# A change to a kernel

A Trainium2 kernel in raw Bass for eight cores. Each change is traced through the code before it is run; then its result is given, and at the end why.

## The inputs

From the reference program:

~~~python
kernel_name = 'mk_seq_postln_d1_jaxref_1024_8173a2'
def setup_inputs(seed: int = 0):
    np.random.seed(seed)
    _w = jnp.asarray
    def _L0_attn_setup():
        import jax, jax.numpy as jnp
        import numpy as np
        B, S, D_IN = (2, 2048, 1024)
        H, D_HEAD = (16, 64)
        key = jax.random.key(seed)
        k1, k2, k3 = jax.random.split(key, 3)
        x = jax.random.normal(k1, (B, S, D_IN), dtype=jnp.float32)
        kernel = jax.random.normal(k2, (3, H, D_IN, D_HEAD), dtype=jnp.float32) * np.float32(np.sqrt(2.0 / D_IN))
        WO = jax.random.normal(k3, (1, H * D_HEAD, D_IN), dtype=jnp.float32) * np.float32(np.sqrt(2.0 / (H * D_HEAD)))
        return {'x': x, 'kernel': kernel, 'WO': WO}
    _L0_attn_in = _L0_attn_setup()
    def _L0_ffn_setup():
        import jax, jax.numpy as jnp
        import numpy as np
        DIM = 1024
        def _reference_tuple_inner(x, W_r, W_k, W_v, mu_r, mu_k):
            B, T, C = x.shape
            x_prev = jnp.concatenate([jnp.zeros((B, 1, C), x.dtype), x[:, :-1, :]], axis=1)
            xr = mu_r * x + (1.0 - mu_r) * x_prev
            xk = mu_k * x + (1.0 - mu_k) * x_prev
            r = jax.nn.sigmoid(jnp.einsum('btc,dc->btd', xr, W_r))
            k = jnp.einsum('btc,dc->btd', xk, W_k)
            k_act = jnp.square(jax.nn.relu(k))
            out = r * jnp.einsum('btc,dc->btd', k_act, W_v)
            new_state = x[:, -1, :]
            return (out, new_state)
        key = jax.random.key(seed)
        ks = jax.random.split(key, 6)
        B, T, C = (8, 2048, DIM)
        x = jax.random.normal(ks[0], (B, T, C), dtype=jnp.float32)
        s = 1.0 / np.sqrt(C)
        W_r = jax.random.uniform(ks[1], (C, C), jnp.float32, -s, s)
        W_k = jax.random.uniform(ks[2], (C, C), jnp.float32, -s, s)
        W_v = jax.random.uniform(ks[3], (C, C), jnp.float32, -s, s)
        mu_r = jax.random.uniform(ks[4], (C,), jnp.float32)
        mu_k = jax.random.uniform(ks[5], (C,), jnp.float32)
        return {'x': x, 'W_r': W_r, 'W_k': W_k, 'W_v': W_v, 'mu_r': mu_r, 'mu_k': mu_k}
    _L0_ffn_in = _L0_ffn_setup()
    _d = {
        "L0_attn_x": _L0_attn_in["x"],
        "L0_attn_kernel": _L0_attn_in["kernel"],
        "L0_attn_WO": _L0_attn_in["WO"],
        "L0_ffn_W_r": _L0_ffn_in["W_r"],
        "L0_ffn_W_k": _L0_ffn_in["W_k"],
        "L0_ffn_W_v": _L0_ffn_in["W_v"],
        "L0_ffn_mu_r": _L0_ffn_in["mu_r"],
        "L0_ffn_mu_k": _L0_ffn_in["mu_k"],
    }
    _x0 = _d["L0_attn_x"]
    _d["L0_attn_x"] = jax.random.normal(jax.random.fold_in(jax.random.key(seed), 1), (16, 2048, 1024), dtype=_x0.dtype)
    del _x0
    return _d
~~~

## The kernel

This version passes the check below. Parts that the changes do not touch are left out, as marked.

~~~python
import contextlib
import numpy as np
import ml_dtypes
import concourse.bass as bass
import concourse.mybir as mybir
from concourse.bass_utils import run_bass_kernel_spmd
F32 = mybir.dt.float32
BF16 = mybir.dt.bfloat16
AF = mybir.ActivationFunctionType
ALU = mybir.AluOpType
D = 1024
S = 2048
NSEQ = 2
NCH = 8
QT = 512
NT = S // QT
NU = NSEQ * NT
NHP = 8
NKT = S // 128
NB = 64
JB = 8
NR = 12
VW = 128
YW = QT + 4
SCALE = 1.0 / 65536.0
EPS = 1e-5
WK, WV, WQ, WO, FR, FK, FV = range(7)
WEIGHT = {"K": WK, "V": WV, "Q": WQ, "WO": WO, "R": FR, "FK": FK, "FV": FV}
GROUPS = ("K", "V", "Q", "WO", "R", "FK", "FV", "ST")
SPLIT = (0, 1, 4, 5, 6, 7)
FULL = 2
def span(h):
    return (0, QT) if h == FULL else (h * 256, h * 256 + 256)
def parts_of(grp):
    kind = grp[0]
    if kind == "K":
        return [(kind, 2 * grp[2] + grp[4], grp[1])]
    if kind == "V":
        return [(kind, 2 * grp[2], grp[1]), (kind, 2 * grp[2] + 1, grp[1])]
    if kind == "ST":
        return []
    return [(kind, grp[2], grp[1], grp[3] if len(grp) > 3 else FULL)]
# ... lines 43 to 64 left out
        for kind in ("R", "FK", "FV"):
            out += [(kind, u, oc, FULL) for oc in range(8)]
    return out + [("ST", u, 1, 0, FULL), ("ST", u, 1, 1, FULL)]
def halves_of(grp):
    _, u, oc, h = grp
    return (FULL,) if u not in SPLIT else (0, 1) if h == FULL else (h,)
def pieces(h):
    return 8 if h == FULL else 4
def plan():
    order = []
    now = {"pe": 0.0, "act": 0.0, "dve": 0.0}
    at = {}
    part, bank_of = {}, {}
    bank, banks_used = [0.0, 0.0], [0]
    later = []
    side, chain = [], []
    def dve(ready, cost):
        now["dve"] = max(now["dve"], ready + 0.1) + cost
        return now["dve"]
    def act(ready, cost):
        now["act"] = max(now["act"], ready + 0.1) + cost
        return now["act"]
    def weight(grp):
        return 0.5 if grp[0] == "V" or len(grp) > 3 and grp[0] != "V" and grp[-1] != FULL and grp[0] != "K" else 1.0
    def quarter(s, q):
        if s == 0 and q == 0:
            out = []
            for tb in range(4):
                out += [("K", s, q, tb, 0), ("K", s, q, tb, 1)]
                if tb == 0:
                    out += [("Q", 0, 0), ("Q", 0, 1)]
                out += [("V", s, q, tb, tt) for tt in range(4)]
            return out
        return [("K", s, q, tb, i) for i in range(2) for tb in range(4)] + [
            ("V", s, q, tb, tt) for tb in range(4) for tt in range(4)]
    def ready(grp):
        kind = grp[0]
        if kind in ("K", "V"):
            _, s, q, tb, i = grp
            if s == 0:
                return max(27.0 if kind == "V" else 0.0, 17.0 if tb == 0 else 27.0 + 10 * tb) if q == 0 else 0.0
            need = [("P", NT - 1, (2 * q + 1) * JB + JB - 1), ("X", 1, tb)]
        elif kind == "Q":
            _, u, oc = grp
            if u == 0:
                return 22.0
            need = [("S", u - 1, oc * JB + JB - 1)]
            if u >= NT:
                need.append(("X", 1, u - NT))
        elif kind == "WO":
            need = [("NM", grp[1], NHP - 1), ("XF", grp[1], grp[2] // 2)]
        elif kind == "ST":
            need = [("WO" if grp[2] == 0 else "FV", grp[1], 7, grp[4])]
        elif kind in ("R", "FK"):
            need = [("MX", grp[1], kind, x, pieces(x) - 1) for x in halves_of(grp)]
        else:
            need = [("FK", grp[1], 7, x) for x in halves_of(grp)] + [
                ("MX", grp[1], "R", x, pieces(x) - 1) for x in ((0, 1) if grp[1] in SPLIT else (FULL,))]
        if any(x not in at for x in need):
            return None
        return max(at[x] for x in need)
    def out_of(tok):
        _, u, w, h, i = tok
        if w == 1 and (h != FULL or i % 2):
            p = i // 2 if h == FULL else i
            order.append(("OUT", u, h, p))
            for x in ([p - 1] if p else []) + ([p] if p == 3 else []):
                if u < NU - 1:
                    order.append(("XF", u + 1, x))
                    at["XF", u + 1, x] = now["dve"] + 8.0 + 3.0 * (p == x)
    def flush(force=None):
        again = True
        while again and later:
            again = False
            for i, (tok, need, cost) in enumerate(later):
                if any(x not in at for x in need):
                    continue
                r = max(at[x] for x in need)
                if tok == force or r <= now["pe"] and now["dve"] <= now["pe"]:
                    later.pop(i)
                    order.append(tok)
                    at[tok] = dve(r, cost)
                    if tok[0] == "AP":
                        out_of(tok)
                    again = True
                    break
    def norm(u, w, h):
        order.append(("LN", u, w, h))
        short = 1.0 if h == FULL else 0.6
        at["var", u, w, h] = dve(now["pe"], 2.3 * short)
        for b in (0, 1):
            if h == FULL or b == bank_of["ST", u, w, 0, h]:
# ... lines 157 to 164 left out
    def piece(queue):
        grp = queue[0]
        kind, u = grp[0], grp[1]
# ... lines 168 to 195 left out
        else:
# ... lines 197 to 201 left out
            now["dve"] += cost * (1.0 if short == 1 or kind == "V" else 0.65)
            at[grp] = now["dve"]
            if u == NU - 1 and kind in ("WO", "FV") and grp[2] % 2:
                order.append(("SQ", u, 0 if kind == "WO" else 1, grp[2] - 1, grp[3]))
                at[grp] = act(now["dve"], 1.3)
        if grp == ("Q", NT - 1, 7):
            order.append(("X", 1, NT - 1))
            at["X", 1, NT - 1] = now["pe"] + 13
        flush()
    def begun(queue):
        return bool(queue) and (0 < part.get(queue[0], 0) or queue[0][0] == "ST" and queue[0][3] == 1)
    def there(queue):
        if not queue:
            return False
        r = ready(queue[0])
        return r is not None and r <= now["pe"]
    def until(goal):
        while goal not in at:
            if any(tok == goal and all(x in at for x in need) for tok, need, _ in later):
                flush(goal)
                continue
            for queue in (chain, side):
                if begun(queue):
                    break
            else:
                queue = side if goal in side else chain
                if not queue or ready(queue[0]) is None:
                    flush(next(tok for tok, need, _ in later if all(x in at for x in need)))
                    continue
            piece(queue)
    waiting = []
    def product():
        u, b = waiting.pop(0)
        hp, j = divmod(b, JB)
        if j == 0:
            now["pe"] = max(now["pe"], at.get("pv", 0.0))
        now["pe"] = max(now["pe"], at["exp", u, b]) + 0.75
        order.append(("P", u, b))
        at["P", u, b] = now["pe"]
        if j == JB - 1:
            if hp:
                until(("NM", u, hp - 1))
            elif u:
                until(("NM", u - 1, 7))
            order.append(("N", u, hp))
            at["pv"] = dve(now["pe"], 0.7)
            at["rec", u, hp] = act(now["pe"], 1.0) + 5.5
            need = [("rec", u, hp)]
            if u:
                need.append(("WO", u - 1, 7, 1 if u - 1 in SPLIT else FULL))
            later.append((("NM", u, hp), need, 0.7))
    order += [("init",)] + [("WARM", i) for i in range(24)]
    for p in range(4):
        order.append(("XF", 0, p))
        at["XF", 0, p] = 0.0
    side += quarter(0, 0) + [("Q", 0, oc) for oc in (2, 3)]
    for q in (1, 2, 3):
        side += quarter(0, q)
        if q < 3:
            side += [("Q", 0, oc) for oc in (2 * q + 2, 2 * q + 3)]
    for u in range(NU):
        s, t = divmod(u, NT)
        nq = [("Q", u + 1, oc) for oc in range(8)] if u < NU - 1 else []
        if u == 3:
            for x in range(NT - 1):
                order.append(("X", 1, x))
                at["X", 1, x] = now["pe"] + 12 * (x + 1)
            side += quarter(1, 0) + nq[0:2] + quarter(1, 1) + nq[2:]
        elif u == 4:
# ... lines 271 to 273 left out
        for b in range(NB):
            hp, j = divmod(b, JB)
            if j == 0:
                until(("Q", u, hp))
            if t == 0 and j % 2 == 0:
                until(("K", s, hp // 2, j // 2, hp % 2))
                until(("V", s, hp // 2, j // 2, 3))
            heavy = sum(8 * weight(x) for x in side if x[0] in "KV")
            quota = 8.0 if heavy else 7.0 if chain and chain[0][0] == "WO" else 4.0
            pace = heavy / (NB - b)
            done = 0.0
            end = at["exp", waiting[0][0], waiting[0][1]] if waiting else now["pe"]
            while True:
                flush()
                early = now["pe"] < end - 0.4
                if begun(chain):
                    queue = chain
# ... lines 291 to 308 left out
            if waiting:
                product()
            waiting.append((u, b))
            if b == 0 and u:
                chain += chain_of(u - 1)
# ... lines 314 to 329 left out
def ordinals(order):
    seen, n = {}, {}
    for tok in order:
        seen[tok[0]] = seen.get(tok[0], 0) + 1
        n[tok] = seen[tok[0]]
    return n
def banks(order):
    place, before, had = {}, {}, [None, None]
    turn = 0
    for tok in order:
        if tok[0] == "mm" and tok[2] == 0:
            grp = tok[1]
            if grp[0] == "ST" and grp[3] == 1 and grp[4] != FULL:
                place[grp], before[grp] = place[grp[:3] + (0, grp[4])], None
            else:
                place[grp], before[grp] = turn % 2, had[turn % 2]
                turn += 1
            had[place[grp]] = grp
    return place, before
def weight_loads(order):
    first, last, end = {}, {}, {}
    for i, tok in enumerate(order):
        if tok[0] == "mm":
            for key in parts_of(tok[1]):
                first.setdefault(key, (i, tok[1]))
                last[key] = tok[1]
                end[key] = i
    loads, holds, seen = {}, [None] * NR, set()
    for key, (begin, grp) in first.items():
        if key in loads:
            continue
        keys = parts_of(grp)
        keys = [x for x in keys if x not in loads]
        slots = sorted(sorted(range(NR), key=lambda i: end[holds[i]] if holds[i] else i - NR)[:len(keys)])
        for key, slot in zip(keys, slots):
            old = holds[slot]
            assert old is None or end[old] < begin
            holds[slot] = key
            loads[key] = (slot, old, last[old] if old else None, key[:2] not in seen, grp)
            seen.add(key[:2])
    return loads
def build_nc():
    nc = bass.Bass("TRN2", target_bir_lowering=False, dynamic_dma_scratch_size=8192)
    xT = nc.dram_tensor("xT", [NSEQ, D, S], F32, kind="ExternalInput")
    wts = nc.dram_tensor("wts", [7, 8, 128, 1024], F32, kind="ExternalInput")
    mus = nc.dram_tensor("mus", [128, 18], F32, kind="ExternalInput")
    outT = nc.dram_tensor("outT", [NSEQ, D, S], F32, kind="ExternalOutput")
    wsc = nc.dram_tensor("wsc", [7, 8, 128, 1024], BF16, kind="Internal")
    rsc = nc.dram_tensor("rsc", [2, 4, 256], F32, kind="Internal")
    order = plan()
    n = ordinals(order)
    place, before = banks(order)
    loads = weight_loads(order)
    room, begins = {}, {}
    from_input, from_copy = {}, {}
    for key, (slot, old, after, fresh, grp) in loads.items():
        room.setdefault(after, []).append(key)
        begins.setdefault(grp, []).append(key)
        from_input[key] = (from_input[old] if old else 0) + fresh
        from_copy[key] = (from_copy[old] if old else 0) + (not fresh)
    with contextlib.ExitStack() as ctx:
        sbt = lambda name, shape, dt: ctx.enter_context(nc.sbuf_tensor(name, shape, dt))
        pst = lambda name, shape: ctx.enter_context(nc.psum_tensor(name, shape, F32))
        sem = lambda name: ctx.enter_context(nc.semaphore(name))
        KTB = sbt("ktb", [128, NHP * S], BF16)
        VTB = sbt("vtb", [128, NKT * NHP * VW], BF16)
        XTB = sbt("xtb", [128, NT * NCH * QT], BF16)
        WR = sbt("wr", [128, NR * 1024], BF16)
        QTB = sbt("qtb", [128, NCH * QT], BF16)
        PB = sbt("pb", [128, 2 * 2048], BF16)
        ABA = sbt("aba", [128, NCH * QT], BF16)
        XKA = sbt("xka", [128, NCH * QT], BF16)
        XRA = sbt("xra", [128, NCH * QT], BF16)
        RG = sbt("rg", [128, NCH * QT], BF16)
        Y1 = sbt("y1", [128, NCH * YW], F32)
        SA = [sbt("sa0", [128, QT], F32), sbt("sa1", [128, QT], F32)]
        SB = [sbt("sb0", [128, QT], F32), sbt("sb1", [128, QT], F32)]
        TA = [sbt("ta0", [128, QT], F32), sbt("ta1", [128, QT], F32)]
        DN = [sbt("dn0", [128, QT], F32), sbt("dn1", [128, QT], F32)]
        LD = sbt("ld", [128, 256], F32)
        RC = [sbt("rc0", [128, 256], F32), sbt("rc1", [128, 256], F32)]
        SF = sbt("sf", [128, QT], F32)
        REST = sbt("rest", [128, 16], F32)
        SG = sbt("sg", [128, QT], F32)
        LNM = sbt("lnm", [128, QT], F32)
        RST = sbt("rst", [128, QT], F32)
        ONES = sbt("ones", [128, 128], BF16)
        ONE = sbt("one", [128, 32], BF16)
        MUS = sbt("musb", [128, 18], F32)
        SQ = [pst("psa", [128, 1024]), pst("psb", [128, 1024])]
        PV = pst("pspv", [128, 512])
        DS = pst("psds", [128, 512])
        BANK = [pst("psg0", [128, 512]), pst("psg1", [128, 512])]
        mus_in = sem("mus_in")
        x_in = [sem(f"x_in{t}") for t in range(NT)]
        xf_in = [sem(f"xf_in{p}") for p in range(4)]
        y_out = [sem(f"y_out{p}") for p in range(4)]
        wts_in = [sem(f"wts_in{i}") for i in range(NR)]
        wsc_in = [sem(f"wsc_in{i}") for i in range(NR)]
        wsc_out = [sem(f"wsc_out{i}") for i in range(NR)]
        rec_out = [sem("rec_out0"), sem("rec_out1")]
        dn_in = [sem("dn_in0"), sem("dn_in1")]
        mm_done = {kind: sem(f"{kind}_mm") for kind in GROUPS}
        S_mm, P_mm = sem("S_mm"), sem("P_mm")
        exp_done, R_ev, R_done = sem("exp_done"), sem("R_ev"), sem("R_done")
        ds_ev, rec_done, rstd_done, a_step = sem("ds_ev"), sem("rec_done"), sem("rstd_done"), sem("a_step")
        sq_done, scaled_done = sem("sq_done"), sem("scaled_done")
        const_set = sem("const_set")
        K_ev, V_ev, Q_ev, WO_ev = sem("K_ev"), sem("V_ev"), sem("Q_ev"), sem("WO_ev")
        FK_ev, kact_done, FV_ev = sem("FK_ev"), sem("kact_done"), sem("FV_ev")
        mean_ev, var_ev = sem("mean_ev"), sem("var_ev")
        pv_ev, norm_done = sem("pv_ev"), sem("norm_done")
        ysq_done, y2sq_done, apply_done = sem("ysq_done"), sem("y2sq_done"), sem("apply_done")
        mix_done, y2_done, v_step = sem("mix_done"), sem("y2_done"), sem("v_step")
        def ch(buf, k, c0=0, c1=QT):
            return buf[:, k * QT + c0:k * QT + c1]
        def y1c(j, c0=0, c1=QT, shift=0):
            return Y1[:, j * YW + 4 + c0 - shift:j * YW + 4 + c1 - shift]
        def ch2(buf, k, c0, c1):
            return bass.AP(buf, k * QT + c0, [[NCH * QT, 128], [QT, 2], [1, c1 - c0]])
        def y1c2(j, c0, c1, shift=0):
            return bass.AP(Y1, j * YW + 4 + c0 - shift, [[NCH * YW, 128], [YW, 2], [1, c1 - c0]])
        def twice(buf, c0, c1):
            return bass.AP(buf, c0, [[QT, 128], [0, 2], [1, c1 - c0]])
        def both(buf, w):
            return bass.AP(buf, 0, [[QT, 128], [w, 2], [1, w]])
        def k_act(u, oc, c0=0, c1=QT):
            return ch(XTB if u in SPLIT else XRA, oc, c0, c1)
        def freed(tok):
            kind = tok[0]
            if kind == "ST":
                return (mean_ev if tok[3] == 0 else var_ev), n["LN", tok[1], tok[2], tok[4]]
            ev = {"K": K_ev, "V": V_ev, "Q": Q_ev, "WO": WO_ev, "R": R_ev, "FK": FK_ev, "FV": FV_ev}
            return ev[kind], n[tok]
        with nc.Block() as block:
            @block.tensor
            def _(pe):
                def mm(out, lhsT, rhs, start, stop, tp=None):
                    return pe.matmul(out, lhsT, rhs, start=start, stop=stop, tile_position=tp,
                                     skip_group_check=True)
                def mm4(out, lhsT, rhs, start, stop):
                    for c in range(4):
                        last = mm(out[32 * c:32 * c + 32], lhsT[:, 32 * c:32 * c + 32], rhs, start, stop, (0, 32 * c))
                    return last
                for tok in order:
                    kind = tok[0]
                    if kind == "mm":
# ... lines 477 to 490 left out
                        wb = [loads[key][0] * 1024 for key in parts_of(grp)]
                        if kind == "K" or kind == "V":
                            _, s, q, tb, i = grp
                            if k0 == 0:
                                pe.wait_ge(x_in[tb], 16 * (s + 1))
                            for k in range(k0, k1):
# ... lines 497 to 500 left out
                                else:
                                    w = bass.AP(WR, wb[0] + k * 128, [[NR * 1024, 128], [wb[1] - wb[0], 2], [1, 128]])
                                    last = mm4(out[:, 0:256], XTB[:, x + i * 128:x + (i + 1) * 128], w,
                                              k == 0, k == 7)
# ... lines 505 to 515 left out
                            o0 = 256 if h != FULL and x else 0
                            for k in range(k0, k1):
                                last = mm4(out[:, o0:o0 + c1 - c0], ONES[:, :], ch(XKA if x else RG, k, c0, c1),
                                          k == 0, k == 7)
                        else:
                            u, oc = grp[1], grp[2]
                            h = FULL if kind == "Q" else grp[3]
                            c0, c1 = span(h)
                            if k0 == 0:
                                if kind == "Q":
                                    pe.wait_ge(x_in[u % NT], 16 * (u // NT + 1))
                                elif kind == "WO" and oc == 0:
                                    pe.wait_ge(norm_done, n["NM", u, NHP - 1])
                                elif kind in ("R", "FK") and oc == 0:
                                    for x in halves_of(grp):
                                        pe.wait_ge(mix_done, n["MX", u, kind, x, pieces(x) - 1])
                                elif kind == "FV" and oc == 0:
                                    pe.wait_ge(kact_done, n["FK", u, 7, halves_of(grp)[-1]])
                            for k in range(k0, k1):
                                if kind == "Q":
                                    src = XTB[:, ((u % NT) * NCH + k) * QT:((u % NT) * NCH + k + 1) * QT]
                                elif kind == "FV":
                                    src = k_act(u, k, c0, c1)
                                else:
                                    src = ch({"WO": ABA, "R": XRA, "FK": XKA}[kind], k, c0, c1)
                                last = mm4(out[:, 0:c1 - c0], WR[:, wb[0] + k * 128:wb[0] + (k + 1) * 128], src,
                                          k == 0, k == 7)
                        if k1 == 8:
                            last.then_inc(mm_done[kind], 1)
                    elif kind == "WARM":
                        if n[tok] == 1:
                            pe.wait_ge(const_set, 1)
                        mm4(SQ[1][:, 0:512], ONES[:, :], bass.AP(ONES, 0, [[128, 128], [0, 4], [1, 128]]), True, True)
                    elif kind == "S":
                        _, u, b = tok
                        s, t = divmod(u, NT)
                        hp, j = divmod(b, JB)
                        if j == 0:
                            pe.wait_ge(Q_ev, n["Q", u, hp])
# ... lines 555 to 564 left out
                    elif kind == "P":
# ... lines 566 to 578 left out
                        for e in range(2):
                            kt = 2 * j + e
                            for c in range(4):
                                v = (kt * NHP + hp) * VW + 32 * c
                                w = pb + 1024 * e + 512 * (c // 2)
                                mm(PV[32 * c:32 * c + 32, :], VTB[:, v:v + 32], PB[:, w:w + 512],
# ... lines 585 to 595 left out
            def _(act):
                step = 0
                act.wait_ge(mus_in, 16)
                for tok in order:
# ... lines 600 to 603 left out
                        if g > 2:
                            act.wait_ge(P_mm, g - 2)
                        for e in range(2):
                            act.wait_ge(S_mm, 2 * (g - 1) + e + 1)
                            act.activation(PB[:, pb + 1024 * e:pb + 1024 * (e + 1)], SQ[e][:, :], AF.Exp,
                                           scale=SCALE).then_inc(exp_done, 1)
                    elif kind == "N":
                        act.wait_ge(P_mm, n["P", tok[1], tok[2] * JB + JB - 1])
                        if n[tok] > 1:
                            act.wait_ge(rec_done, n[tok] - 1)
                        act.activation(LD[:, :], DS[:, 0:256], AF.Ln).then_inc(ds_ev, 1)
                        if n[tok] > 2:
                            act.wait_ge(rec_out[n[tok] % 2], 16 * ((n[tok] - 1) // 2))
                        act.wait_ge(ds_ev, n[tok])
                        act.activation(RC[n[tok] % 2][:, :], LD[:, :], AF.Exp, scale=-1.0).then_inc(rec_done, 1)
                    elif kind == "LN":
                        _, u, w, h = tok
                        c0, c1 = span(h)
                        act.wait_ge(var_ev, n[tok])
                        act.activation(RST[:, c0:c1], RST[:, c0:c1], AF.Ln, bias=MUS[:, 16:17]).then_inc(a_step, 1)
                        step += 1
                        act.wait_ge(a_step, step)
                        act.activation(RST[:, c0:c1], RST[:, c0:c1], AF.Exp, scale=-0.5).then_inc(rstd_done, 1)
                    elif kind == "R":
                        _, u, oc, h = tok
# ... lines 629 to 650 left out
                    elif kind == "MX" and tok[1] == NU - 1:
                        _, u, to, h, i = tok
                        c0, c1 = span(h)
                        act.wait_ge(apply_done, n["AP", u, 0, h, i])
                        act.wait_ge(mix_done, n[tok] - 2)
                        for e in range(2):
                            j = 2 * i + e
                            col = j + (8 if to == "FK" else 0)
                            inst = act.activation(SB[n[tok] % 2][:, e * 256:e * 256 + 256], y1c(j, c0, c1), AF.Copy,
                                                  scale=MUS[:, col:col + 1])
                        inst.then_inc(scaled_done, 1)
            @block.vector
            def _(dve):
                steps = [0]
                def own(inst):
                    steps[0] += 1
                    inst.then_inc(v_step, 1)
                    return steps[0]
                def settle(at=None):
                    dve.wait_ge(v_step, steps[0] if at is None else at)
                last_mix = {tok[1]: tok for tok in order if tok[0] == "MX"}
                own(dve.memset(Y1[:, 0:4], 0.0))
# ... lines 673 to 679 left out
                def squares(oc, h, done):
                    c0, c1 = span(h)
                    if h == FULL:
                        rg, xka, y = ch(RG, oc), ch(XKA, oc), y1c(oc)
                    else:
                        rg, xka, y = ch2(RG, oc - 1, c0, c1), ch2(XKA, oc - 1, c0, c1), y1c2(oc - 1, c0, c1)
                    own(dve.tensor_copy(rg, y))
                    settle()
                    dve.tensor_tensor(xka, rg, rg, ALU.mult).then_inc(done, 1 if h == FULL else 2)
                for tok in order:
                    kind = tok[0]
                    if kind == "K":
# ... lines 692 to 694 left out
                        if s:
                            dve.wait_ge(S_mm, 2 * n["S", NT - 1, hp * JB + JB - 1])
                        dve.tensor_copy(KTB[:, hp * S + tb * QT: hp * S + (tb + 1) * QT],
                                        BANK[place[tok]][:, :]).then_inc(K_ev, 1)
                    elif kind == "V":
                        _, s, q, tb, tt = tok
                        dve.wait_ge(mm_done["V"], n[tok])
                        if s:
                            dve.wait_ge(P_mm, n["P", NT - 1, (2 * q + 1) * JB + JB - 1])
                        elif tok == ("V", 0, 0, 0, 0):
                            dve.wait_ge(const_set, 1)
                        c = ((tb * 4 + tt) * NHP + 2 * q) * VW
                        src = BANK[place[tok]]
                        dve.tensor_copy(VTB[:, c:c + 256], src[:, 0:256]).then_inc(V_ev, 1)
                    elif kind == "Q":
                        _, u, oc = tok
                        dve.wait_ge(mm_done["Q"], n[tok])
                        if u:
                            dve.wait_ge(S_mm, 2 * n["S", u - 1, oc * JB + JB - 1])
                        dve.tensor_copy(ch(QTB, oc), BANK[place[tok]][:, :]).then_inc(Q_ev, 1)
                    elif kind == "N":
                        _, u, hp = tok
                        i = n[tok] % 2
                        dve.wait_ge(P_mm, n["P", u, hp * JB + JB - 1])
                        if n[tok] > 2:
                            dve.wait_ge(norm_done, n[tok] - 2)
                        dve.tensor_copy(TA[i][:, :], PV[:, :]).then_inc(pv_ev, 1)
                    elif kind == "NM":
                        _, u, hp = tok
                        g = n["N", u, hp]
                        dve.wait_ge(dn_in[g % 2], 16 * ((g + 1) // 2))
                        dve.wait_ge(pv_ev, g)
                        if u:
                            dve.wait_ge(mm_done["WO"], n["WO", u - 1, 7, 1 if u - 1 in SPLIT else FULL])
                        dve.tensor_tensor(ABA[:, hp * QT:(hp + 1) * QT], TA[g % 2][:, :], DN[g % 2][:, :],
                                          ALU.mult).then_inc(norm_done, 1)
                    elif kind == "WO":
                        _, u, oc, h = tok
                        c0, c1 = span(h)
                        dve.wait_ge(mm_done["WO"], n[tok])
                        if oc % 2 == 0 and h != 1:
                            dve.wait_ge(xf_in[oc // 2], 16 * (u + 1))
                        dve.tensor_tensor(y1c(oc, c0, c1), BANK[place[tok]][:, 0:c1 - c0], y1c(oc, c0, c1),
                                          ALU.add).then_inc(WO_ev, 1)
                        if u < NU - 1 and (oc % 2 or h == FULL):
                            dve.wait_ge(WO_ev, n[tok])
                            squares(oc, h, ysq_done)
                    elif kind == "LN":
# ... lines 743 to 748 left out
                        dve.wait_ge(mean_ev, n[tok])
                        own(dve.tensor_tensor(RST[:, c0:c1], LNM[:, c0:c1], LNM[:, c0:c1], ALU.mult))
                        settle()
                        dve.scalar_tensor_tensor(RST[:, c0:c1], RST[:, c0:c1], -1.0,
                                                 BANK[sq][:, o0:o0 + c1 - c0], ALU.mult, ALU.add).then_inc(var_ev, 1)
                    elif kind == "AP":
                        _, u, w, h, i = tok
                        c0, c1 = span(h)
# ... lines 757 to 767 left out
                        settle()
                        dve.tensor_tensor(y, sa, rstd, ALU.mult).then_inc(apply_done, 1)
                    elif kind == "MX":
                        _, u, to, h, i = tok
# ... lines 772 to 777 left out
                        if u < NU - 1:
                            dve.wait_ge(apply_done, n["AP", u, 0, h, i])
                            if n[tok] > 2:
                                dve.wait_ge(mix_done, n[tok] - 2)
# ... lines 782 to 799 left out
                        if tok == last_mix.get(u):
                            own(inst)
                            settle()
                            inst = dve.tensor_copy(
                                bass.AP(Y1, 3, [[NCH * YW, 128], [YW, 8], [1, 1]]),
                                bass.AP(Y1, QT + 3, [[NCH * YW, 128], [YW, 8], [1, 1]]))
                        inst.then_inc(mix_done, 1)
                    elif kind == "FK":
                        _, u, oc, h = tok
# ... lines 809 to 817 left out
                        dve.wait_ge(FK_ev, n[tok])
                        dve.tensor_tensor(k_act(u, oc, c0, c1), tmp, tmp, ALU.mult).then_inc(kact_done, 1)
                    elif kind == "FV":
                        _, u, oc, h = tok
# ... lines 822 to 830 left out
                        dve.tensor_tensor(SF[:, 0:w], ch(RG, oc, c0, c1), BANK[place[tok]][:, 0:w],
                                          ALU.mult).then_inc(FV_ev, 1)
                        dve.wait_ge(FV_ev, n[tok])
                        dve.tensor_tensor(y1c(oc, c0, c1), SF[:, 0:w], y1c(oc, c0, c1), ALU.add).then_inc(y2_done, 1)
                        if u < NU - 1 and (oc % 2 or h == FULL):
                            dve.wait_ge(y2_done, n[tok])
                            squares(oc, h, y2sq_done)
            @block.sync
            def _(sp):
                def load(key):
                    slot, old, after, fresh, _ = loads[key]
                    sp.wait_ge(mm_done[old[0]], n[after])
                    if loads[old][3]:
                        sp.wait_ge(wsc_out[slot], 16 * from_input[old])
                    sp.dma_start(WR[:, slot * 1024:(slot + 1) * 1024],
                                 wsc[WEIGHT[key[0]], key[1], :, :]).then_inc(wsc_in[slot], 16)
                def keep(key):
                    slot = loads[key][0]
                    sp.wait_ge(wts_in[slot], 16 * from_input[key])
                    sp.dma_start(wsc[WEIGHT[key[0]], key[1], :, :],
                                 WR[:, slot * 1024:(slot + 1) * 1024]).then_inc(wsc_out[slot], 16)
                    stored[key[:2]] = (slot, 16 * from_input[key])
                def put(u, hp):
                    g = n["N", u, hp]
                    sp.wait_ge(rec_done, g)
                    if g > 2:
                        sp.wait_ge(dn_in[g % 2], 16 * ((g - 1) // 2))
                    sp.dma_start(rsc[g % 2, :, :], bass.AP(RC[g % 2], 0, [[32 * 256, 4], [1, 256]])).then_inc(
                        rec_out[g % 2], 16)
                def spread(u, hp):
                    g = n["N", u, hp]
                    sp.wait_ge(rec_out[g % 2], 16 * ((g + 1) // 2))
                    if g > 2:
                        sp.wait_ge(norm_done, g - 2)
                    sp.dma_start(DN[g % 2][:, :], bass.AP(rsc, (g % 2) * 1024, [[512, 2], [0, 64], [1, 512]])).then_inc(
                        dn_in[g % 2], 16)
                def reload(key):
                    slot, value = stored[key[:2]]
                    sp.wait_ge(wsc_out[slot], value)
                    load(key)
                stored, held, early = {}, [], []
                taken = set()
                sp.dma_start(MUS[:, :], mus[:, :]).then_inc(mus_in, 16)
                for tok in order:
                    if tok[0] == "N":
                        held.append((tok[1], tok[2]))
                    elif held and (tok[0] == "S" or tok == ("NM",) + held[0]):
                        if held[0] not in taken:
                            put(*held[0])
                            taken.add(held[0])
                        if tok[0] == "NM" or tok[2] % JB == 2:
                            spread(*held.pop(0))
                    if tok[0] == "mm" and tok[2] == 0:
                        for key in begins.get(tok[1], []):
                            if loads[key][3]:
                                keep(key)
                                for again in [x for x in early if x[:2] == key[:2]]:
                                    early.remove(again)
                                    reload(again)
                    for key in room.get(tok, []):
                        if not loads[key][3]:
                            if key[:2] in stored:
                                reload(key)
                            else:
                                early.append(key)
            @block.gpsimd
            def _(pool):
                def x_tile(s, t):
                    return bass.AP(xT, s * D * S + t * QT, [[S, 128], [128 * S, 8], [1, QT]])
                def load_x(s, t):
                    if s:
                        pool.wait_ge(mm_done["K"], n["K", 0, 3, t, 1])
                        pool.wait_ge(mm_done["V"], n["V", 0, 3, t, 3])
                        pool.wait_ge(mm_done["Q"], n["Q", t, 7])
                        if t == 0:
                            pool.wait_ge(mm_done["FV"], n["FV", 1, 7, FULL])
                    pool.dma_start(bass.AP(XTB, t * NCH * QT, [[NT * NCH * QT, 128], [QT, 8], [1, QT]]),
                                   x_tile(s, t)).then_inc(x_in[t], 16)
                def load_w(key):
                    slot, old, after, fresh, _ = loads[key]
                    if old is not None:
                        pool.wait_ge(mm_done[old[0]], n[after])
                        if loads[old][3]:
                            pool.wait_ge(wsc_out[slot], 16 * from_input[old])
                    pool.dma_start(WR[:, slot * 1024:(slot + 1) * 1024],
                                   wts[WEIGHT[key[0]], key[1], :, :]).then_inc(wts_in[slot], 16)
                first = room[None]
                load_w(first[0])
                load_x(0, 0)
                for key in first[1:]:
                    load_w(key)
                for t in range(1, NT):
                    load_x(0, t)
                for tok in order:
                    kind = tok[0]
                    if kind == "X":
                        load_x(tok[1], tok[2])
                    elif kind == "XF":
                        _, u, p = tok
                        s, t = divmod(u, NT)
                        if u:
                            pool.wait_ge(y_out[p], 16 * u)
                        pool.dma_start(bass.AP(Y1, 2 * p * YW + 4, [[NCH * YW, 128], [YW, 2], [1, QT]]),
                                       bass.AP(xT, s * D * S + 2 * p * 128 * S + t * QT,
                                               [[S, 128], [128 * S, 2], [1, QT]])).then_inc(xf_in[p], 16)
                    elif kind == "OUT":
                        _, u, h, p = tok
                        s, t = divmod(u, NT)
                        c0, c1 = span(h)
                        pool.wait_ge(apply_done, n["AP", u, 1, h, 2 * p + 1 if h == FULL else p])
                        pool.dma_start(
                            bass.AP(outT, s * D * S + 2 * p * 128 * S + t * QT + c0, [[S, 128], [128 * S, 2], [1, c1 - c0]]),
                            y1c2(2 * p, c0, c1)).then_inc(y_out[p], 16)
                    for key in room.get(tok, []):
                        if loads[key][3]:
                            load_w(key)
                for p in range(4):
                    pool.wait_ge(y_out[p], 16 * (NU + 1))
    return nc
_NC_CACHE = [None]
def kernel(L0_attn_x, L0_attn_kernel, L0_attn_WO, L0_ffn_W_r, L0_ffn_W_k,
# ... lines 952 to 960 left out
    B = x.shape[0]
    ncore = 8
    def by_chunk(w):
        return np.ascontiguousarray(w.reshape(8, 128, 8, 128).transpose(2, 1, 0, 3)).reshape(8, 128, D)
# ... lines 965 to 990 left out
~~~

## The check

Each version is built for the chip and then run in the instruction-level simulator with its race detector on. The run must end, and the outputs must be finite and agree with the reference within bounds. A version can fail by a data race, a semaphore race, a deadlock, NaN or inf, wrong values, a read of memory that it has not written, or a refusal by the build. The simulator fills memory that was never written with NaN and refuses most reads of bytes that still belong to an earlier tile.

## Change 1, to the kernel above

~~~diff
--- before.py
+++ after.py
@@ -19,7 +19,7 @@
 NKT = S // 128
 NB = 64
 JB = 8
-NR = 12
+NR = 10
 VW = 128
 YW = QT + 4
 SCALE = 1.0 / 65536.0
@@ -112,7 +112,7 @@
             if u >= NT:
                 need.append(("X", 1, u - NT))
         elif kind == "WO":
-            need = [("NM", grp[1], NHP - 1), ("XF", grp[1], grp[2] // 2)]
+            need = [("NM", grp[1], NHP - 1, 1), ("XF", grp[1], grp[2] // 2)]
         elif kind == "ST":
             need = [("WO" if grp[2] == 0 else "FV", grp[1], 7, grp[4])]
         elif kind in ("R", "FK"):
@@ -240,16 +240,17 @@
         at["P", u, b] = now["pe"]
         if j == JB - 1:
             if hp:
-                until(("NM", u, hp - 1))
+                until(("NM", u, hp - 1, 1))
             elif u:
-                until(("NM", u - 1, 7))
+                until(("NM", u - 1, 7, 1))
             order.append(("N", u, hp))
             at["pv"] = dve(now["pe"], 0.7)
-            at["rec", u, hp] = act(now["pe"], 1.0) + 5.5
+            at["rec", u, hp] = act(now["pe"], 0.95)
             need = [("rec", u, hp)]
             if u:
                 need.append(("WO", u - 1, 7, 1 if u - 1 in SPLIT else FULL))
-            later.append((("NM", u, hp), need, 0.7))
+            for half in (0, 1):
+                later.append((("NM", u, hp, half), need, 1.6))
     order += [("init",)] + [("WARM", i) for i in range(24)]
     for p in range(4):
         order.append(("XF", 0, p))
@@ -375,7 +376,6 @@
     mus = nc.dram_tensor("mus", [128, 18], F32, kind="ExternalInput")
     outT = nc.dram_tensor("outT", [NSEQ, D, S], F32, kind="ExternalOutput")
     wsc = nc.dram_tensor("wsc", [7, 8, 128, 1024], BF16, kind="Internal")
-    rsc = nc.dram_tensor("rsc", [2, 4, 256], F32, kind="Internal")
     order = plan()
     n = ordinals(order)
     place, before = banks(order)
@@ -405,7 +405,6 @@
         SA = [sbt("sa0", [128, QT], F32), sbt("sa1", [128, QT], F32)]
         SB = [sbt("sb0", [128, QT], F32), sbt("sb1", [128, QT], F32)]
         TA = [sbt("ta0", [128, QT], F32), sbt("ta1", [128, QT], F32)]
-        DN = [sbt("dn0", [128, QT], F32), sbt("dn1", [128, QT], F32)]
         LD = sbt("ld", [128, 256], F32)
         RC = [sbt("rc0", [128, 256], F32), sbt("rc1", [128, 256], F32)]
         SF = sbt("sf", [128, QT], F32)
@@ -427,8 +426,6 @@
         wts_in = [sem(f"wts_in{i}") for i in range(NR)]
         wsc_in = [sem(f"wsc_in{i}") for i in range(NR)]
         wsc_out = [sem(f"wsc_out{i}") for i in range(NR)]
-        rec_out = [sem("rec_out0"), sem("rec_out1")]
-        dn_in = [sem("dn_in0"), sem("dn_in1")]
         mm_done = {kind: sem(f"{kind}_mm") for kind in GROUPS}
         S_mm, P_mm = sem("S_mm"), sem("P_mm")
         exp_done, R_ev, R_done = sem("exp_done"), sem("R_ev"), sem("R_done")
@@ -525,7 +522,7 @@
                                 if kind == "Q":
                                     pe.wait_ge(x_in[u % NT], 16 * (u // NT + 1))
                                 elif kind == "WO" and oc == 0:
-                                    pe.wait_ge(norm_done, n["NM", u, NHP - 1])
+                                    pe.wait_ge(norm_done, n["NM", u, NHP - 1, 1])
                                 elif kind in ("R", "FK") and oc == 0:
                                     for x in halves_of(grp):
                                         pe.wait_ge(mix_done, n["MX", u, kind, x, pieces(x) - 1])
@@ -613,7 +610,7 @@
                             act.wait_ge(rec_done, n[tok] - 1)
                         act.activation(LD[:, :], DS[:, 0:256], AF.Ln).then_inc(ds_ev, 1)
                         if n[tok] > 2:
-                            act.wait_ge(rec_out[n[tok] % 2], 16 * ((n[tok] - 1) // 2))
+                            act.wait_ge(norm_done, 2 * (n[tok] - 2))
                         act.wait_ge(ds_ev, n[tok])
                         act.activation(RC[n[tok] % 2][:, :], LD[:, :], AF.Exp, scale=-1.0).then_inc(rec_done, 1)
                     elif kind == "LN":
@@ -717,17 +714,22 @@
                         i = n[tok] % 2
                         dve.wait_ge(P_mm, n["P", u, hp * JB + JB - 1])
                         if n[tok] > 2:
-                            dve.wait_ge(norm_done, n[tok] - 2)
+                            dve.wait_ge(norm_done, 2 * (n[tok] - 2))
                         dve.tensor_copy(TA[i][:, :], PV[:, :]).then_inc(pv_ev, 1)
                     elif kind == "NM":
-                        _, u, hp = tok
+                        _, u, hp, half = tok
                         g = n["N", u, hp]
-                        dve.wait_ge(dn_in[g % 2], 16 * ((g + 1) // 2))
+                        dve.wait_ge(rec_done, g)
                         dve.wait_ge(pv_ev, g)
                         if u:
                             dve.wait_ge(mm_done["WO"], n["WO", u - 1, 7, 1 if u - 1 in SPLIT else FULL])
-                        dve.tensor_tensor(ABA[:, hp * QT:(hp + 1) * QT], TA[g % 2][:, :], DN[g % 2][:, :],
-                                          ALU.mult).then_inc(norm_done, 1)
+                        for c in (2 * half, 2 * half + 1):
+                            w = 256 * (c % 2)
+                            for p in (64 * half, 64 * half + 32):
+                                inst = dve.tensor_tensor(ABA[p:p + 32, hp * QT + w:hp * QT + w + 256],
+                                                         TA[g % 2][p:p + 32, w:w + 256],
+                                                         RC[g % 2][32 * c:32 * c + 32, :], ALU.mult)
+                        inst.then_inc(norm_done, 1)
                     elif kind == "WO":
                         _, u, oc, h = tok
                         c0, c1 = span(h)
@@ -850,36 +852,13 @@
                     sp.dma_start(wsc[WEIGHT[key[0]], key[1], :, :],
                                  WR[:, slot * 1024:(slot + 1) * 1024]).then_inc(wsc_out[slot], 16)
                     stored[key[:2]] = (slot, 16 * from_input[key])
-                def put(u, hp):
-                    g = n["N", u, hp]
-                    sp.wait_ge(rec_done, g)
-                    if g > 2:
-                        sp.wait_ge(dn_in[g % 2], 16 * ((g - 1) // 2))
-                    sp.dma_start(rsc[g % 2, :, :], bass.AP(RC[g % 2], 0, [[32 * 256, 4], [1, 256]])).then_inc(
-                        rec_out[g % 2], 16)
-                def spread(u, hp):
-                    g = n["N", u, hp]
-                    sp.wait_ge(rec_out[g % 2], 16 * ((g + 1) // 2))
-                    if g > 2:
-                        sp.wait_ge(norm_done, g - 2)
-                    sp.dma_start(DN[g % 2][:, :], bass.AP(rsc, (g % 2) * 1024, [[512, 2], [0, 64], [1, 512]])).then_inc(
-                        dn_in[g % 2], 16)
                 def reload(key):
                     slot, value = stored[key[:2]]
                     sp.wait_ge(wsc_out[slot], value)
                     load(key)
-                stored, held, early = {}, [], []
-                taken = set()
+                stored, early = {}, []
                 sp.dma_start(MUS[:, :], mus[:, :]).then_inc(mus_in, 16)
                 for tok in order:
-                    if tok[0] == "N":
-                        held.append((tok[1], tok[2]))
-                    elif held and (tok[0] == "S" or tok == ("NM",) + held[0]):
-                        if held[0] not in taken:
-                            put(*held[0])
-                            taken.add(held[0])
-                        if tok[0] == "NM" or tok[2] % JB == 2:
-                            spread(*held.pop(0))
                     if tok[0] == "mm" and tok[2] == 0:
                         for key in begins.get(tok[1], []):
                             if loads[key][3]:
@@ -917,10 +896,12 @@
                 first = room[None]
                 load_w(first[0])
                 load_x(0, 0)
-                for key in first[1:]:
+                for key in first[1:6]:
                     load_w(key)
                 for t in range(1, NT):
                     load_x(0, t)
+                for key in first[6:]:
+                    load_w(key)
                 for tok in order:
                     kind = tok[0]
                     if kind == "X":
~~~

### Trace

**Step 1, the hunks in order.**
- `NR` goes from 12 to 10: `WR` shrinks by two slots, and `wts_in`, `wsc_in`, `wsc_out` shrink with it.
- The `WO` readiness and the `until` calls name `("NM", u, hp, 1)`. Each `N` queues two `NM` tokens, half 0 and half 1. `at["rec"]` loses the 5.5 delay.
- `rsc`, `DN`, `rec_out` and `dn_in` are removed, as are `put`, `spread`, `held` and `taken` on the sync queue.
- ScalarE's guard on `RC` becomes `norm_done >= 2*(n-2)`; VectorE's guard on `TA` becomes the same.
- `NM` now waits on `rec_done` and issues four `tensor_tensor` instructions on 32 partitions by 256 columns, with one increment.
- The initial weight loads are split around the x loads.

**Step 2, slots.** Does `WR` still fit its users? `weight_loads` uses `range(NR)`, and `WR`'s access patterns use `NR * 1024` as the row. `first = room[None]` holds the ten keys whose `old` is None. Pool issues `first[0]`, x tile 0, `first[1:6]`, x tiles 1 to 3, then `first[6:]`. None of these waits, since `old is None` and `s` is 0, so the reorder delays data but makes no cycle. `assert old is None or end[old] < begin` could fire only if at least nine of the ten slots were live; parts of a group number at most two and each queue works on few groups. The full order depends partly on omitted lines, so this stays a small residue. SBUF use falls: `DN` and two weight slots go, so there is no space question.

**Step 3, removed names.** Does any printed line still use `rec_out`, `dn_in`, `DN`, `rsc`, `held` or `taken`? ScalarE's wait was changed, `NM` was changed, and the sync loop lost its branch. `stored, early = {}, []` still feeds `keep` and `reload`. No leftover is printed.

**Step 4, values.** The old path read rows 0, 32, 64 and 96 of `RC` into four rows of 256. `[[512, 2], [0, 64], [1, 512]]` gave rows 0 and 1 to partitions 0–63 and rows 2 and 3 to 64–127. The new loop at half 0 takes c=0, w=0 and c=1, w=256, for p=0 and 32. At half 1 it takes c=2, w=0 and c=3, w=256, for p=64 and 96. Row blocks and columns agree. The new reads cover all 32 rows of each block rather than its first. ScalarE writes `RC[...][:, :]` whole, so those bytes are written. Equality of the 32 rows depends on the matmul into `DS`, whose lines are left out; `ONE` being `[128, 32]` is consistent with it.

**Step 5, semaphores.** For g=1 there is no guard. For g=3 ScalarE overwrites `RC[1]` after `norm_done >= 2`, which is both halves of g=1 when tokens run in order. The increment is on the last of four instructions. ScalarE's and VectorE's queues are strict FIFO, per the Trainium skill's PSUM page, so that last increment stands behind its siblings. `NM` waits `rec_done >= g` for `RC` and `pv_ev >= g` for `TA`. For g=16, `norm_done >= 28` plays the same part. The `LD` guard `rec_done >= n-1` is untouched.

**Step 6, can half 1 be placed before half 0?** `flush(force)` walks `later` in order; half 0 is skipped if it is not ready by time, and `tok == force` then takes half 1. At `until(("NM", u, 0, 1))` this could happen just after the last `WO` group of u-1, when `at[WO]` exceeds `now["pe"]`. Half 0 then follows later. For hp=0 the counts still cover: `N` of g needs 2*(g-2), and only g-1 would be short. The dangerous case is hp=7, where `WO` waits `n["NM", u, 7, 1]`. Its `rec` comes soon after the product and half 0 stands first in the list, so natural flushing takes half 0 first; when the chain is blocked, `flush(next(...))` also takes the first ready token. An inversion there is unlikely but not excluded by the omitted lines.

**Step 7, does any engine wait on itself?** `until(("NM", u, hp - 1, 1))` places half 1 before the next `N` token. ScalarE's wait at `N` g concerns g-2, whose `NM` tokens stand earlier in VectorE's order. `NM` g needs `rec_done` g, which ScalarE posts from `N` g, earlier in the same order. No cycle appears.

**Step 8, are the new operands legal?** The instruction is:

`dve.tensor_tensor(ABA[p:p + 32, ...], TA[g % 2][p:p + 32, w:w + 256], RC[g % 2][32 * c:32 * c + 32, :], ALU.mult)`

Both `TA` and `RC` come from `sbt`, so both inputs are SBUF tensors. Start partitions by trip:
- c=0, p=0: 0 and 0, equal.
- c=0, p=32: 32 and 0, different.
- c=1, p=0: 0 and 32, different.
- c=1, p=32: 32 and 32, equal.
- c=2, p=64: equal; c=2, p=96: 96 and 64, different.
- c=3, p=64: 64 and 96, different; c=3, p=96: equal.

Half of the instructions start their two SBUF inputs in different quadrants. The Trainium skill's VectorE page states that the compiler back end compares the start partitions of the SBUF inputs of `tensor_tensor` and refuses the instruction with NCC_IBIR297 when they differ. The removed code multiplied `TA[g % 2][:, :]` by `DN[g % 2][:, :]`, both starting at partition 0, so it never met this rule; the DMA through `rsc` moved the rows to matching partitions.

**Step 9, the same pair at run time.** That page also makes such an instruction an A that can hang a later VectorE instruction reading a shared quadrant through the second interface. For c=0, p=32, `RC` is read in quadrant 0. The next trip, c=1, p=0, has first input quadrant 0 against 1 before it, so it is held, and the hang condition is broken there. After that, the c=1, p=32 trip changes quadrant again and is held. The refusal therefore comes first in any case.

**Step 10, weighing.** The forecast is a refused build: two of the four multiplies in every `NM` token carry SBUF inputs at unequal start partitions, whatever the schedule. The `flush` inversion and the slot assertion are only possible, and rank below. What could make it pass is a build in which that back-end rule is not applied, since values, counts and order otherwise hold.

Verdict before the run: the build refuses it (chance of passing: 24 in 100).

### Result

The version failed with a data race.

~~~text
RaceCondition: Single-core race (core 0)
READ(rc1) without proper synchronization with prior op WRITE(rc1) which is Activation instruction #414, but this READ is only synchronized with Activation instructions through #410.
Prior Instruction I-36848 : ACT Activation out=[dt.float32@rc1_set:[[256, 128], [1, 256]]] in=[dt.float32@ld_set:[[256, 128], [1, 256]], 0, -1, 0] func=ActivationFunctionType.Exp  update:S[rec_done]++1
Current Instruction I-40748 : DVE TensorTensor out=[dt.bfloat16@aba_set+1024:[[4096, 32], [1, 256]]] in=[dt.float32@ta1_set:[[512, 32], [1, 256]], dt.float32@rc1_set:[[256, 32], [1, 256]]] op=AluOpType.mult 
~~~

## Trying a fix

The ABA offset 1024 is hp 2, columns 0 to 255, half 0, so g = 8u + 3 and RC[1]. Its own write is covered by `rec_done >= g`, so ScalarE's #414 is the write of N g+2. Between #410 and #414 likely stand two score exps and the Ln: the read follows VectorE's N g+2, whose P_mm wait reaches #410. Step 6 saw the inversion but misjudged the count: `flush(goal)` takes half 1 past a half 0 held back by `now["dve"] <= now["pe"]`. Both halves up to g-1, half 1 of g and one half of g+1 make 2g, releasing RC and TA early. The one-half `until` calls, set by the change, permit this. Half 0 must be forced first at both; that also mends TA and WO's wait.

~~~diff
--- before.py
+++ after.py
@@ -241,6 +241,8 @@
         if j == JB - 1:
             if hp:
+                until(("NM", u, hp - 1, 0))
                 until(("NM", u, hp - 1, 1))
             elif u:
+                until(("NM", u - 1, 7, 0))
                 until(("NM", u - 1, 7, 1))
             order.append(("N", u, hp))
~~~

Both halves share one readiness list and half 0 is queued first, so forcing it before half 1 keeps every pair in order and complete before the next N. Then 2*(n-2) counts exactly the finished pairs. No count or space changes. The order of tokens moves, so the ten weight slots or a left-out line could expose a second fault. The unequal start partitions did not stop the build, since the run reached the simulator. Chance of passing: 83 in 100.

The patched version passed the check.

The run confirms that forcing half 0 at both `until` calls removes the reported race; it does not test either call alone, and the patched version was not run on a chip. The patch cures the fault and keeps the whole change. It gives up only the scheduler's freedom to run half 1 first and to leave half 0 until after the next `N`. `WO`'s readiness still names half 1 alone; half 1's `need` could name half 0 as well. That #410 and #414 lie around two score exps and the `Ln` rests on left-out lines, as the cause's "likely" says. Which of the two time tests in `flush`, `r <= now["pe"]` or `now["dve"] <= now["pe"]`, held half 0 back is not shown either; the forced token skips both.

## Why change 1 failed

The rule comes from the code: `N` of head g+2 may reuse `TA[g % 2]` and `RC[g % 2]` only after both halves of head g, yet `norm_done >= 2 * (n[tok] - 2)` merely counts increments and cannot tell which half posted them. Before the change, one `NM` token per head, placed by `until` before the next `N`, made the count exact.

A chip would be harmed too: on VectorE's own queue `tensor_copy(TA[i][:, :], PV[:, :])` of g+2 precedes the late multiply, which then takes another head's numerator.

The trace in hindsight. Step 6 found the inversion, then dropped it: "natural flushing takes half 0 first" holds, but the forced flush is the one that inverts, and the step discussed only hp=0 and hp=7. Its sentence "For hp=0 the counts still cover" is false: it tests only the next `N`, while the buffers of the short head are reused one `N` later. Step 5 rested on "when tokens run in order" and never recounted with a half missing. Step 7 checked only for cycles, and its statement that the `NM` tokens of g-2 "stand earlier in VectorE's order" is false for a half 0 left in `later`. Step 10's "values, counts and order otherwise hold" inherits these errors.

Step 8 put a refusal first. The start-partition mismatch is real in the code, and the Trainium skill's VectorE page says the compiler back end refuses it with NCC_IBIR297. The run shows that this check's build accepted such a program, and the patched version keeps the same four multiplies and passes. So this check did not apply that rule; whether the compiler back end would refuse the program is not shown. Step 9's held-instruction argument agrees with that page's model, but "The refusal therefore comes first in any case" was false here.

To carry over. When one scheduled token is split into two that share a counting semaphore, check whether the scheduler can leave the first behind the second. Where it can, recount every wait on that semaphore with the first one missing; the inversion is harmless only if both halves are done before anything that the count releases.
